# A change to a kernel

A Trainium2 kernel in raw Bass. Each change is traced through the code before it is run; then its result is given, and at the end why.

## The inputs

From the reference program:

~~~python
kernel_name = 'mk_seq_postln_d1_jaxref_r8_8682ca'
_drawn_inputs = setup_inputs
def setup_inputs(seed: int=0):
    np.random.seed(seed)
    _w = jnp.asarray
    def _L0_attn_setup():
        import jax, jax.numpy as jnp
        import numpy as np
        import math
        B, T, E = (1, 256, 128)
        H = 16
        D = E // H
        L = 64
        key = jax.random.key(seed)
        ks = jax.random.split(key, 7)
        s = lambda fan: 1.0 / math.sqrt(fan)
        return {'hidden_states': jax.random.normal(ks[0], (B, T, E), dtype=jnp.float32), 'Wq': jax.random.normal(ks[1], (E, E), dtype=jnp.float32) * s(E), 'Wk_down': jax.random.normal(ks[2], (L, E), dtype=jnp.float32) * s(E), 'Wv_down': jax.random.normal(ks[3], (L, E), dtype=jnp.float32) * s(E), 'q_to_latent': jax.random.normal(ks[4], (H, D, L), dtype=jnp.float32) * s(D), 'v_up': jax.random.normal(ks[5], (H, L, D), dtype=jnp.float32) * s(L), 'Wout': jax.random.normal(ks[6], (E, E), dtype=jnp.float32) * s(E)}
    _L0_attn_in = _L0_attn_setup()
    def _L0_ffn_setup():
        import jax, jax.numpy as jnp
        import numpy as np
        B, S, D = (4, 256, 128)
        E, H, TOP_K = (8, 256, 2)
        key = jax.random.key(seed)
        k_x, k_g, k_w1, k_w2, k_w3 = jax.random.split(key, 5)
        s_d = 1.0 / np.sqrt(D)
        s_h = 1.0 / np.sqrt(H)
        return {'x': jax.random.normal(k_x, (B, S, D), dtype=jnp.float32), 'w_gate': jax.random.normal(k_g, (D, E), dtype=jnp.float32) * s_d, 'w1': jax.random.normal(k_w1, (E, D, H), dtype=jnp.float32) * s_d, 'w3': jax.random.normal(k_w3, (E, D, H), dtype=jnp.float32) * s_d, 'w2': jax.random.normal(k_w2, (E, H, D), dtype=jnp.float32) * s_h}
    _L0_ffn_in = _L0_ffn_setup()
    _d = {'L0_attn_hidden_states': _L0_attn_in['hidden_states'], 'L0_attn_Wq': _L0_attn_in['Wq'], 'L0_attn_Wk_down': _L0_attn_in['Wk_down'], 'L0_attn_Wv_down': _L0_attn_in['Wv_down'], 'L0_attn_q_to_latent': _L0_attn_in['q_to_latent'], 'L0_attn_v_up': _L0_attn_in['v_up'], 'L0_attn_Wout': _L0_attn_in['Wout'], 'L0_ffn_w_gate': _L0_ffn_in['w_gate'], 'L0_ffn_w1': _L0_ffn_in['w1'], 'L0_ffn_w3': _L0_ffn_in['w3'], 'L0_ffn_w2': _L0_ffn_in['w2']}
    _x0 = _d['L0_attn_hidden_states']
    _d['L0_attn_hidden_states'] = jax.random.normal(jax.random.fold_in(jax.random.key(seed), 1), (16, 512, 128), dtype=_x0.dtype)
    del _x0
    return _d
def setup_inputs(seed=0):
    import zlib
    import numpy as np
    out = dict(_drawn_inputs(seed))
    spreads = {}
    factors = {}
    for name, (base, spread) in spreads.items():
        noise = np.random.default_rng([zlib.crc32(name.encode()), seed]).standard_normal(out[name].shape)
        drawn = base * np.exp(spread * noise) if base else spread * noise
        out[name] = jnp.asarray(drawn.astype(out[name].dtype))
    for name, factor in factors.items():
        out[name] = (out[name] * factor).astype(out[name].dtype)
    return out
~~~

## The kernel

This version passes the check below. Parts that the changes do not touch are left out, as marked.

~~~python
import concourse.bass as bass
from concourse import mybir
from contextlib import ExitStack
FP32 = mybir.dt.float32
BF16 = mybir.dt.bfloat16
INT32 = mybir.dt.int32
UINT32 = mybir.dt.uint32
ALU = mybir.AluOpType
ACT = mybir.ActivationFunctionType
AX = mybir.AxisListType
P = 128
NEG = -1e30
EPS = 1e-5
PARTS = 3
Q_ROWS = [(0, 0, 3), (3, 1, 2), (5, 2, 1)]
K_ROWS = [(0, 0, 3), (3, 0, 2), (5, 0, 1)]
SLOTS = 6
MAX_ROW = 96
STACK = 3
class Batch:
    def __init__(self, turns, off, count):
        self.turns, self.off, self.count = turns, off, count
        self.num = turns * STACK + off
        self.buf = off % STACK
        self.round = turns + off // STACK
    def plus(self, k):
        return Batch(self.turns, self.off + k, self.count)
    @property
    def exists(self):
        return not isinstance(self.num, int) or 0 <= self.num < self.count
def wait(eng, sem, value):
    if not isinstance(value, int) or value > 0:
        eng.wait_ge(sem, value)
def wait_apart(eng, sem, value, passed):
    if not isinstance(value, int):
        eng.wait_ge(sem, value)
        eng.sem_inc(passed, 1)
    elif value > 0:
        eng.wait_ge(sem, value)
def over_batches(eng, count, step):
    full_from, full_to = 3, count - 2
    turns = (full_to - full_from) // STACK
    for b in range(-2, full_from):
        step(Batch(0, b, count))
    if turns:
        with eng.Fori(0, turns) as i:
            for u in range(STACK):
                step(Batch(i, full_from + u, count))
    for b in range(full_from + turns * STACK, count + 2):
        step(Batch(0, b, count))
def build(nc, hidden, Wq, Wk_down, Wv_down, q_to_latent, v_up, Wout, w_gate, w1, w3, w2, out):
    B, T, E = hidden.shape
    H, D, L = q_to_latent.shape
    TT = T // P
    QUAD = 4
    QUADS = H // QUAD
    HP = QUAD // 2
    EB = 10
    MB = EB // 2
    CT = 32
    SC = float(L) ** -0.5
    X = w_gate.shape[1]
    TOP = 2
    F = w1.shape[2]
    FC = F // P
    TOKENS = B * T
    REGION = TOKENS + P
    ROW = E + 2
    SPARE = X * REGION
    JOBS = -(-(TOP * TOKENS + X * (P - 1)) // P)
    JOBS += JOBS % 2
    NOWHERE = float(4 * TOKENS)
    xs_dram = nc.dram_tensor("expert_rows", (SPARE + P, ROW), FP32, kind="Internal").ap()
    y_dram = nc.dram_tensor("expert_results", (TOP * TOKENS, E), FP32, kind="Internal").ap()
    x1_dram = nc.dram_tensor("x1", (TOKENS, E), FP32, kind="Internal").ap()
    keep = ExitStack()
    base = keep.enter_context(nc.sbuf_tensor("next_row", [P, X], FP32))
    ident = keep.enter_context(nc.sbuf_tensor("ident", [P, P], FP32))
    eps_col = keep.enter_context(nc.sbuf_tensor("eps_col", [P, 1], FP32))
    region0 = keep.enter_context(nc.sbuf_tensor("region0", [P, X], FP32))
    job_x = keep.enter_context(nc.sbuf_tensor("job_x", [1, JOBS], INT32))
    job_row = keep.enter_context(nc.sbuf_tensor("job_row", [1, JOBS], INT32))
    probs = keep.enter_context(nc.sbuf_tensor("probs", [P, 2, EB, T], FP32))
# ... lines 84 to 86 left out
    with ctx:
        def sb(name, shape, dt=FP32):
            return ctx.enter_context(nc.sbuf_tensor(name, shape, dt))
        def ps(name, shape, dt=FP32):
            return ctx.enter_context(nc.psum_tensor(name, shape, dt))
        def sem(name):
            return ctx.enter_context(nc.semaphore(name))
        def sems(name, n):
            return [sem(f"{name}{i}") for i in range(n)]
        def dram(name, shape, dt=FP32):
            return nc.dram_tensor(name, shape, dt, kind="Internal").ap()
# ... lines 98 to 112 left out
        woutT = sb("woutT", [P, E])
        x_in = sb("x_in", [P, STACK, TT, E])
        x_res = sb("x_res", [P, STACK, TT, E])
        xT = sb("xT", [P, T])
        qk_parts = [sb("q_parts", [P, PARTS, T], BF16), sb("k_parts", [P, PARTS, T], BF16)]
        qk_rest = [sb("q_rest", [P, T]), sb("k_rest", [P, T])]
        q_stack = [sb(f"q_stack{i}", [P, H, T], BF16) for i in range(STACK)]
        k_stack = [sb(f"k_stack{i}", [P, H, T], BF16) for i in range(STACK)]
        v_aug = sb("v_aug", [P, STACK, TT * H * 2 * D + CT - 2 * D])
        part_max = sb("part_max", [P, QUADS * HP, 5, 4])
        row_max = sb("row_max", [P, H, TT])
# ... lines 124 to 138 left out
        before = sb("before", [P, P], BF16)
# ... lines 140 to 170 left out
        padding = sb("padding", [P, ROW])
        values_flat = v_aug[0:1].rearrange("p s n -> p (s n)")
        probs_flat = probs[0:1, 1].rearrange("p k t -> p (k t)")
        past_end, inside, first = [a.rearrange("p (j x) -> p j x", x=X) for a in (
# ... lines 175 to 182 left out
        s_wt = sem("weight_product_done")
        s_wc = sem("weight_copied")
        s_zero = sems("stacks_cleared", STACK)
        s_vones = sem("v_ones_made")
        s_xin = sems("x_in_loaded", STACK)
        s_xres = sems("x_res_loaded", STACK)
        s_xt = sem("x_transposed")
        s_xtc = sem("xT_copied")
        s_proj = sem("q_or_k_projected")
        s_hi = sem("part0_made")
        s_mid = sem("part1_made")
        s_rest = sem("rest_made")
        s_parts = sem("parts_made")
# ... lines 196 to 234 left out
        s_rr = sem("ranks_read")
        s_ro = sem("row_step")
        s_im = sem("image_doubled")
        s_rows = sem("rows_made")
        s_sct = sem("rows_scattered")
        s_pl = sem("plan_step")
        s_padi = sem("padding_rows_known")
        s_pad = sem("padding_stored")
        s_ew = sem("expert_weights_loaded")
        WEIGHTS = 8 * 16
        def exps(b, g, k):
            return (b.num * QUADS + g) * EB + k + 1
        def maxes(b, g, k):
            return (b.num * QUADS + g) * MB + k + 1
        TRI = 6
        def quad(b, g):
            return b.num * QUADS + g
        NX = STACK
        x_dram = hidden.rearrange("b (i p) e -> b p i e", p=P)
        x1_v = x1_dram.rearrange("(b i p) e -> b p i e", p=P, i=TT)
        def clear_stacks(eng, i):
            for n, stack in enumerate((q_stack[i], k_stack[i])):
                eng.memset(stack[:].rearrange("p h t -> p (h t)").bitcast(FP32), 0.0).then_inc(s_zero[i], 1)
            eng.wait_ge(s_zero[i], 2)
            eng.memset(k_stack[i][MAX_ROW:P], 1.0).then_inc(s_zero[i], 1)
            eng.wait_ge(s_zero[i], 3)
        block = ctx.enter_context(nc.Block())
        @block.sync
        def _(sp):
            sp.dma_start(wq_nat[:], Wq).then_inc(s_w, 16)
            sp.dma_start(wout_nat[:], Wout).then_inc(s_w, 16)
            sp.dma_start(qtl_nat[:], q_to_latent.rearrange("h d l -> (h d) l")).then_inc(s_w, 16)
            sp.dma_start(wkd[:], Wk_down).then_inc(s_w, 16)
            sp.dma_start(wg[:], w_gate).then_inc(s_w, 16)
            sp.dma_start(wvd[:], Wv_down).then_inc(s_w, 16)
            sp.dma_start(vup[:, 0:H // 2], v_up[0:H // 2].rearrange("h l d -> l h d")).then_inc(s_w, 16)
            sp.dma_start(vup[:, H // 2:H], v_up[H // 2:H].rearrange("h l d -> l h d")).then_inc(s_w, 16)
            def store_parts(b, w):
                sp.wait_ge(s_parts, 2 * b.num + w + 1)
                for p in range(PARTS):
                    sp.dma_start(parts_dram[w][b.buf][p].rearrange("d h t -> h d t"), qk_parts[w][:, p, :])\
                      .then_inc(s_pst[w][b.buf], 16)
            def load_stack(b, w):
                parts, rows, stack = parts_dram[w][b.buf], (Q_ROWS, K_ROWS)[w], (q_stack, k_stack)[w][b.buf]
                sp.wait_ge(s_pst[w][b.buf], PARTS * 16 * (b.round + 1))
                sp.wait_ge(s_zero[b.buf], 3)
                wait(sp, s_sc, exps(b.plus(-STACK), QUADS - 1, EB - 1))
                for first, part, n in rows:
                    dst = stack[first * D:(first + n) * D].rearrange("p h t -> p (h t)")
                    if w == 0:
                        src = parts[part:part + 1].rearrange("o d h t -> o d (h t)").broadcast_to([n, D, H * T])
                    else:
                        src = parts[part:part + n].rearrange("o d h t -> (o d) (h t)")
                    sp.dma_start(dst, src).then_inc(s_stk[b.buf], 16)
            def step(b):
                done, prev, nxt, far = b.plus(-2), b.plus(-1), b.plus(1), b.plus(2)
                if far.exists:
                    wait(sp, s_xt, far.num - STACK + 1)
                    sp.dma_start(x_in[:, far.buf], x_dram[far.num]).then_inc(s_xin[far.buf], 16)
                if prev.exists:
                    sp.dma_start(x_res[:, prev.buf], x_dram[prev.num]).then_inc(s_xres[prev.buf], 16)
                if done.exists:
                    sp.wait_ge(s_x1, done.num + 1)
                    sp.dma_start(x1_v[done.num], image[:, :, 0, 0:E]).then_inc(s_out, 16)
                if far.exists:
                    store_parts(far, 0)
                if prev.exists:
                    sp.wait_ge(s_oc, quad(prev, QUADS - 1) + 1)
                    dst = heads_dram[prev.buf].rearrange("(g q) r t -> q r g t", q=QUAD)
                    for q in range(QUAD):
                        sp.dma_start(dst[q], heads_out[CT * q:CT * q + D + 1]).then_inc(s_hd[prev.buf], 16)
                if far.exists:
                    load_stack(far, 0)
                if prev.exists:
                    sp.wait_ge(s_hd[prev.buf], QUAD * 16 * (prev.round + 1))
                    wait(sp, s_ht, prev.num)
                    sp.dma_start(denom[:], heads_dram[prev.buf][:, D, :].rearrange("h (c t) -> h c t", c=D))\
                      .then_inc(s_nd[prev.buf], 16)
                    sp.dma_start(numer[:], heads_dram[prev.buf][:, 0:D, :]).then_inc(s_nd[prev.buf], 16)
                if far.exists:
                    store_parts(far, 1)
                    load_stack(far, 1)
                if prev.exists:
                    sp.wait_ge(s_rd, prev.num + 1)
                    sp.dma_start(recip_dram[prev.buf].rearrange("h (c t) -> h c t", c=D), rden[:])\
                      .then_inc(s_rst[prev.buf], 16)
                    sp.wait_ge(s_rst[prev.buf], 16 * (prev.round + 1))
                    sp.dma_start(rden_all[:],
                                 recip_dram[prev.buf].rearrange("h (o t) -> h o t", o=1).broadcast_to([H, D, T]))\
                      .then_inc(s_rl[prev.buf], 16)
                if nxt.exists:
                    sp.wait_ge(s_nmp, nxt.num + 1)
                    for p in range(PARTS):
                        sp.dma_start(q_stack[nxt.buf][MAX_ROW + p:MAX_ROW + p + 1].rearrange("o h (i t) -> o (h i) t", i=TT),
                                     max_parts[:, p, :]).then_inc(s_nmd[nxt.buf], 16)
            over_batches(sp, B, step)
            sp.wait_ge(s_pv, QUADS * B)
# ... lines 332 to 344 left out
        def _(pool):
# ... lines 346 to 349 left out
                               pattern=[[-1, P]], channel_multiplier=1).then_inc(s_const, 1)
            pool.affine_select(out=ahead[:], in_=ahead[:], compare_op=ALU.is_ge, fill=NEG, base=0,
                               pattern=[[0, 2], [-1, P]], channel_multiplier=1).then_inc(s_const, 1)
            pool.wait_ge(s_const, 4)
            pool.tensor_copy(ident_bf[:], ident[:]).then_inc(s_const, 1)
            pool.memset(eps_col[:], EPS).then_inc(s_const, 1)
            pool.memset(ones_bf[:], 1.0).then_inc(s_const, 1)
            pool.memset(tmp_f[:], 1.0).then_inc(s_const, 1)
            pool.iota(iota_i[:], pattern=[[1, X]], base=0, channel_multiplier=0).then_inc(s_const, 1)
            pool.iota(dest_i[:], pattern=[[P, TT], [TOKENS, TOP]], base=0, channel_multiplier=1).then_inc(s_const, 1)
            pool.wait_ge(s_const, 10)
            pool.affine_select(out=tmp_f[:], in_=tmp_f[:], compare_op=ALU.is_gt, fill=0.0, base=0,
                               pattern=[[1, P]], channel_multiplier=-1).then_inc(s_const, 1)
            pool.wait_ge(s_const, 11)
            pool.tensor_copy(before[:], tmp_f[:]).then_inc(s_const, 1)
            pool.iota(iota_ji[:], pattern=[[1, JOBS]], base=0, channel_multiplier=0).then_inc(s_const, 1)
            pool.memset(ones_x[:], 1.0).then_inc(s_const, 1)
            pool.memset(padding[:], 0.0).then_inc(s_const, 1)
            pool.wait_ge(s_const, 15)
            pool.memset(padding[:, E + 1:E + 2], NOWHERE).then_inc(s_const, 1)
            for i in range(STACK):
                pool.memset(v_aug[:, i], 1.0).then_inc(s_vones, 1)
            for i in range(1, STACK):
                clear_stacks(pool, i)
            def step(b):
                prev, far, done = b.plus(-1), b.plus(2), b.plus(-2)
                def clear_future(g, pr):
                    k, pt = 5 * pr, probs[:, g % 2]
                    full = pt[:, k:k + 2, 0:P]
                    wait_apart(pool, s_exp, exps(b, g, k + 1), s_passed_pool)
                    pool.affine_select(out=full, in_=full, compare_op=ALU.is_ge, fill=0.0, base=0,
                                       pattern=[[0, 2], [1, P]], channel_multiplier=-1).then_inc(s_tri, 1)
                    odd = pt[:, k + 2:k + 4, 0:2 * P].rearrange("p e (i t) -> p e i t", i=2)
                    wait_apart(pool, s_exp, exps(b, g, k + 3), s_passed_pool)
                    pool.affine_select(out=odd, in_=odd, compare_op=ALU.is_ge, fill=0.0, base=0,
                                       pattern=[[0, 2], [0, 2], [1, P]], channel_multiplier=-1).then_inc(s_tri, 1)
                    both = pt[:, k + 4, :].rearrange("p (e t) -> p e t", e=2)[:, :, 0:P]
                    wait_apart(pool, s_exp, exps(b, g, k + 4), s_passed_pool)
                    pool.affine_select(out=both, in_=both, compare_op=ALU.is_ge, fill=0.0, base=0,
                                       pattern=[[0, 2], [1, P]], channel_multiplier=-1).then_inc(s_tri, 1)
                def last_part(w):
                    wait_apart(pool, s_mid, 2 * far.num + w + 1, s_passed_pool)
                    pool.tensor_tensor(qk_parts[w][:, 2, :], qk_rest[w][:], qk_parts[w][:, 1, :], ALU.subtract)\
                        .then_inc(s_parts, 1)
                def scatter(tiles):
                    wait_apart(pool, s_rows, done.num + 1, s_passed_pool)
                    wait_apart(pool, s_im, done.num + 1, s_passed_pool)
                    for i in tiles:
                        for j in range(TOP):
                            pool.indirect_dma_start(
                                out=xs_dram, out_offset=bass.IndirectOffsetOnAxis(ap=row_i[:, i, j:j + 1], axis=0),
                                in_=image[:, i, j, :], in_offset=None).then_inc(s_sct, 16)
                for g in range(QUADS):
                    for pr in range(HP):
                        if b.exists:
                            clear_future(g, pr)
                        if (g, pr) in ((0, 1), (1, 0)) and far.exists:
                            last_part(g)
                        if (g, pr) == (1, 1) and done.exists:
                            wait_apart(pool, s_x1, done.num + 1, s_passed_pool)
                            pool.tensor_copy(image[:, :, 1, 0:E], image[:, :, 0, 0:E]).then_inc(s_im, 1)
                        if (g, pr) == (2, 1) and prev.exists:
                            wait_apart(pool, s_rl[prev.buf], 16 * (prev.round + 1), s_passed_pool)
                            wait_apart(pool, s_nd[prev.buf], 2 * 16 * (prev.round + 1), s_passed_pool)
                            wait_apart(pool, s_op, prev.num, s_passed_pool)
                            pool.tensor_tensor(headsT[:], numer[:], rden_all[:], ALU.mult).then_inc(s_ht, 1)
                        if g == 3 and done.exists:
                            scatter(range(TT // HP * pr, TT // HP * (pr + 1)))
            over_batches(pool, B, step)
            pool.wait_ge(s_sct, TT * TOP * 16 * B)
        @block.tensor
        def _(pe):
            pe.wait_ge(s_w, WEIGHTS)
            pe.wait_ge(s_const, 3)
            pe.transpose(misc[:, 0:P], wq_nat[:], ident[:]).then_inc(s_wt, 1)
            pe.transpose(misc[:, P:2 * P], wout_nat[:], ident[:]).then_inc(s_wt, 1)
            pe.transpose(misc[0:L, 2 * P:3 * P], qtl_nat[:], ident[:]).then_inc(s_wt, 1)
            pe.wait_ge(s_wc, 3)
            pe.matmul(misc[:, 0:P], wkd[:], qtlT[:], start=True, stop=True).then_inc(s_wt, 1)
            pe.matmul(misc[:, P:2 * P], wvd[:], vup[:].rearrange("l h d -> l (h d)"), start=True, stop=True)\
              .then_inc(s_wt, 1)
            pe.wait_ge(s_wc, 5)
            pe.wait_ge(s_wc, 5)
            def score_unit(b, g, k):
                n = exps(b, g, k)
                if k == 0 and g == 0:
                    pe.wait_ge(s_nmd[b.buf], PARTS * 16 * (b.round + 1))
                wait(pe, s_exp, n - 2)
                bank, kk, pr = score[:, k % 2], k % 5, k // 5
                ks, qs = k_stack[b.buf], q_stack[b.buf]
                R = MAX_ROW + PARTS
                def mm(c0, j, h, start):
                    return pe.matmul(bank[:, c0:c0 + T - P * j], ks[0:R, h, P * j:P * j + P], qs[0:R, h, P * j:T],
                                     start=start, stop=True, skip_group_check=True)
                h0 = QUAD * g + 2 * pr
                if kk < 2:
                    last = mm(0, 0, h0 + kk, True)
                elif kk < 4:
                    mm(0, 3, h0 + kk - 2, True)
                    last = mm(P, 1, h0 + kk - 2, False)
                else:
                    mm(0, 2, h0, True)
                    last = mm(2 * P, 2, h0 + 1, False)
                last.then_inc(s_sc, 1)
            def max_bank(b, g, k):
# ... lines 455 to 459 left out
                bank, kk, pr = maxs[:, (g * MB + k // 2) % 2, k % 2], k % 5, k // 5
                ks, qs = k_stack[b.buf], q_stack[b.buf]
                def mm(c0, i, h, start):
                    pe.matmul(bank[:, c0:c0 + P * (i + 1)], qs[0:MAX_ROW, h, P * i:P * i + P],
                              ks[0:MAX_ROW, h, 0:P * (i + 1)], start=start, stop=False, skip_group_check=True)
                def mask(cols, n):
                    return pe.matmul(cols, ident_bf[:], ahead[:, 0:n], start=False, stop=True, skip_group_check=True)
# ... lines 467 to 480 left out
            def attend(b, g, j):
# ... lines 482 to 487 left out
                for q in range(QUAD):
# ... lines 489 to 496 left out
                    else:
                        src = pt[:, 5 * pr + 2 + e, 0:P]
                    last = pe.matmul(attn[CT * q:CT * (q + 1), P * j:T], v_aug[:, b.buf, v0:v0 + CT], src,
                                     start=j == 0, stop=j == TT - 1)
                if j == TT - 1:
                    last.then_inc(s_pv, 1)
            def small(b, g, k):
                prev, nxt, far = b.plus(-1), b.plus(1), b.plus(2)
                done = b.plus(-2)
                if (g, k) == (0, 0) and far.exists:
                    pe.wait_ge(s_xin[far.buf], 16 * (far.round + 1))
                    wait(pe, s_vc, far.num)
                    wait(pe, s_nmr, b.num + 1)
                    wait(pe, s_rr, done.num)
                    wait(pe, s_res, done.num + 1)
                    for i in range(TT):
                        last = pe.transpose(misc[:, P * i:P * i + P], x_in[:, far.buf, i, :], ident[:])
                    last.then_inc(s_xt, 1)
                if (g, k) in ((0, 3), (0, 7)) and far.exists:
                    w = int(k == 7)
                    if w == 0:
                        pe.wait_ge(s_xtc, far.num + 1)
# ... lines 519 to 533 left out
                    last.then_inc(s_x1t, 1)
                if (g, k) == (1, 9) and done.exists:
                    pe.wait_ge(s_x1tc, done.num + 1)
                    for i in range(TT):
                        last = pe.matmul(misc[:, X * i:X * i + X], x1T[:, P * i:P * i + P], wg[:], start=True, stop=True)
                    last.then_inc(s_lg, 1)
                if (g, k) == (2, 7) and done.exists:
                    pe.wait_ge(s_oh, done.num + 1)
                    n = 0
                    for j in range(TOP):
                        ch = chosen_bf[:, :, j, :]
                        pe.matmul(misc[:, 0:TT * X].rearrange("p (i x) -> p i x", i=TT), before[:], ch, start=j == 0, stop=False,
                                  skip_group_check=True)
                        for s in range(1, TT):
                            pe.matmul(misc[:, s * X:TT * X].rearrange("p (i x) -> p i x", x=X), ones_bf[:], ch[:, 0:TT - s],
                                      start=False, stop=False, skip_group_check=True)
                        for i in range(TT):
                            last = pe.matmul(misc[:, TT * X:TT * X + X], ones_bf[:], ch[:, i], start=False, stop=True,
                                             skip_group_check=True)
                    last.then_inc(s_rk, 1)
                if (g, k) == (3, 2) and nxt.exists:
                    pe.wait_ge(s_rm, nxt.num + 1)
                    if far.exists:
                        pe.wait_ge(s_vc, far.num + 1)
                    wait(pe, s_rr, done.num + 1)
                    wait_apart(pe, s_res, prev.num, s_passed_pe)
                    pe.transpose(misc[0:H * TT, 0:P], row_max[:].rearrange("p h i -> p (h i)"), ident[:]).then_inc(s_nmt, 1)
                if (g, k) == (3, 6) and prev.exists:
                    if nxt.exists:
                        pe.wait_ge(s_nmr, nxt.num + 1)
                    wait(pe, s_rr, done.num + 1)
                    wait(pe, s_res, prev.num)
                    pe.wait_ge(s_ht, prev.num + 1)
                    for i in range(TT):
                        last = pe.matmul(misc[:, P * i:P * i + P], headsT[:, P * i:P * i + P], woutT[:], start=True, stop=True)
                    last.then_inc(s_op, 1)
            def step(b):
                for g in range(QUADS):
                    mb, mg = (b.plus(1), g + 1) if g + 1 < QUADS else (b.plus(2), 0)
                    pb, pg = (b, g - 1) if g else (b.plus(-1), QUADS - 1)
                    for k in range(EB):
                        if b.exists:
                            score_unit(b, g, k)
                        small(b, g, k)
                        if mb.exists:
                            max_bank(mb, mg, k)
                        if pb.exists and k % 2 and k > 1:
                            attend(pb, pg, k // 2 - 1)
            over_batches(pe, B, step)
        @block.scalar
        def _(act):
            act.preload_act_table_set("natural_log_exp_and_others")
            def step(b):
                prev, nxt, far, done = b.plus(-1), b.plus(1), b.plus(2), b.plus(-2)
                for g in range(QUADS):
                    ob, og = (b, g - 2) if g >= 2 else (b.plus(-1), g + QUADS - 2)
                    for k in range(EB):
                        if b.exists:
                            if k == 0:
                                wait(act, s_pv, quad(b, g) - 1)
                            act.wait_ge(s_sc, exps(b, g, k))
                            act.activation(probs[:, g % 2, k, :], score[:, k % 2], ACT.Exp).then_inc(s_exp, 1)
                        if (g, k) == (0, 1) and far.exists:
                            act.wait_ge(s_xt, far.num + 1)
                            wait(act, s_v, far.num)
                            act.activation(xT[:], misc[:], ACT.Copy).then_inc(s_xtc, 1)
                        if (g, k) in ((0, 7), (1, 1)) and far.exists:
                            w = g
                            act.wait_ge(s_rest, 2 * far.num + w + 1)
                            act.activation(qk_parts[w][:, 1, :], qk_rest[w][:], ACT.Copy).then_inc(s_mid, 1)
                        if (g, k) in ((0, 4), (0, 8)) and far.exists:
                            w = int(k == 8)
                            act.wait_ge(s_proj, 2 * far.num + w + 1)
                            before = far.plus(-1)
                            wait(act, s_pst[w][before.buf], PARTS * 16 * (before.round + 1))
                            act.activation(qk_parts[w][:, 0, :], misc[:], ACT.Copy).then_inc(s_hi, 1)
                        if ob.exists and k == 1 and og % 2 == 0:
                            act.wait_ge(s_pv, quad(ob, og) + 1)
                            if og == 0:
                                before = ob.plus(-1)
                                wait(act, s_hd[before.buf], QUAD * 16 * (before.round + 1))
                            act.activation(heads_out[:, og], attn[:], ACT.Copy).then_inc(s_oc, 1)
                        if (g, k) == (3, 3) and nxt.exists:
                            act.wait_ge(s_nmt, nxt.num + 1)
                            wait(act, s_nmd[b.buf], PARTS * 16 * (b.round + 1))
                            act.activation(max_parts[:, 0, :], misc[0:H * TT, 0:P], ACT.Copy, scale=-1.0).then_inc(s_nm0, 1)
                        if (g, k) == (1, 6) and done.exists:
                            act.wait_ge(s_x1t, done.num + 1)
                            act.activation(x1T[:], misc[:], ACT.Copy).then_inc(s_x1tc, 1)
                        if (g, k) == (2, 6) and done.exists:
                            act.wait_ge(s_gap, done.num + 1)
                            act.activation(odds[:], gap[:], ACT.Exp).then_inc(s_odds, 1)
                        if (g, k) == (0, 2) and done.exists:
                            act.wait_ge(s_st, 2 * (done.num + 1))
                            act.activation(log_var[:], mean_var[:, :, 1], ACT.Ln, bias=eps_col[:]).then_inc(s_ln, 1)
                            act.wait_ge(s_ln, done.num + 1)
                            act.activation(rstd[:], log_var[:], ACT.Exp, scale=-0.5).then_inc(s_rs, 1)
            act.wait_ge(s_const, 6)
            over_batches(act, B, step)
        @block.vector
        def _(dve):
            clear_stacks(dve, 0)
            for n, (dst, src, scale) in enumerate([
                (wqT[:], misc[:, 0:P], SC), (woutT[:], misc[:, P:2 * P], 1.0), (qtlT[:], misc[0:L, 2 * P:3 * P], 1.0),
                (wkT[:], misc[:, 0:P], 1.0), (wvT[:], misc[:, P:2 * P], 1.0),
            ]):
                dve.wait_ge(s_wt, 3 if n < 3 else 5)
                dve.tensor_scalar_mul(dst, src, scale).then_inc(s_wc, 1)
            dve.wait_ge(s_const, 12)
            dve.tensor_copy(iota_x[:], iota_i[:]).then_inc(s_ch, 1)
            dve.tensor_copy(dest[:].rearrange("p i j -> p (i j)"), dest_i[:]).then_inc(s_ch, 1)
            dve.wait_ge(s_ch, 2)
            dve.tensor_scalar_mul(region0[:], iota_x[:], float(REGION)).then_inc(s_ch, 1)
            dve.tensor_scalar_mul(base[:], iota_x[:], float(REGION)).then_inc(s_ch, 1)
            CHOICE, PLACE = 4, 8
            def choose(b):
                n = 4 + CHOICE * b.num
                dve.wait_ge(s_lg, b.num + 1)
                dve.tensor_copy(logits[:].rearrange("p i x -> p (i x)"), misc[:, 0:TT * X]).then_inc(s_ch, 1)
                wait_apart(dve, s_ch, n + 1, s_passed_dve)
                for i in range(TT):
                    last = dve.max(top[:, i], logits[:, i])
                last.then_inc(s_ch, 1)
                dve.wait_ge(s_ch, n + 2)
                dve.tensor_tensor(gap[:], top[:, :, 1], top[:, :, 0], ALU.subtract).then_inc(s_gap, 1)
                for i in range(TT):
                    last = dve.max_index(top_at[:, i], top[:, i], logits[:, i])
                last.then_inc(s_ch, 1)
                dve.wait_ge(s_ch, n + 3)
                dve.tensor_copy(top_f[:], top_at[:, :, 0:TOP]).then_inc(s_ch, 1)
                dve.wait_ge(s_ch, n + 4)
                dve.tensor_tensor(chosen_bf[:].rearrange("p i j x -> p (i j) x"),
                                  iota_x[:].rearrange("p (o x) -> p o x", o=1).to_broadcast([P, TT * TOP, X]),
                                  top_f[:].rearrange("p i (j o) -> p (i j) o", o=1).to_broadcast([P, TT * TOP, X]),
                                  ALU.is_equal).then_inc(s_oh, 1)
# ... lines 669 to 692 left out
            def max_unit(b, g, m):
                dve.wait_ge(s_msc, maxes(b, g, m))
                flat = part_max[:].rearrange("p a k i -> p (a k i)")
                first = (g * MB + m) * 8
                if m == 0 and g == 0:
                    wait(dve, s_rm, b.num)
                dve.tensor_reduce(flat[:, first:first + 8],
                                  maxs[:, (g * MB + m) % 2].rearrange("p c (i t) -> p (c i) t", t=P), AX.X, ALU.max)\
                   .then_inc(s_mx, 1)
            def step(b):
                prev, nxt, far, done = b.plus(-1), b.plus(1), b.plus(2), b.plus(-2)
                for g in range(QUADS):
                    mb, mg = (b.plus(1), g + 1) if g + 1 < QUADS else (b.plus(2), 0)
                    ob, og = (b, g - 2) if g >= 2 else (b.plus(-1), g + QUADS - 2)
                    for m in range(MB):
                        if mb.exists:
                            max_unit(mb, mg, m)
                        if ob.exists and m == 0 and og % 2 == 1:
                            dve.wait_ge(s_pv, quad(ob, og) + 1)
                            dve.tensor_copy(heads_out[:, og], attn[:]).then_inc(s_oc, 1)
                        if (g, m) in ((0, 2), (0, 4)) and far.exists:
                            w = int(m == 4)
                            dve.wait_ge(s_hi, 2 * far.num + w + 1)
                            dve.tensor_tensor(qk_rest[w][:], misc[:], qk_parts[w][:, 0, :], ALU.subtract).then_inc(s_rest, 1)
                        if (g, m) == (1, 1) and far.exists:
                            dve.wait_ge(s_v, far.num + 1)
                            dve.wait_ge(s_vones, far.buf + 1)
                            wait(dve, s_pv, quad(far.plus(-STACK), QUADS - 1) + 1)
                            v_rows = v_aug[:, far.buf, 0:TT * H * 2 * D].rearrange("p (n d) -> p n d", d=2 * D)
                            dve.tensor_copy(v_rows[:, :, 0:D], misc[:].rearrange("p (n d) -> p n d", d=D))\
                               .then_inc(s_vc, 1)
                        if (g, m) == (2, 1) and done.exists:
                            choose(done)
                        if (g, m) == (2, 4) and done.exists:
                            place(done)
                        if (g, m) == (1, 4) and prev.exists:
                            dve.wait_ge(s_nd[prev.buf], 2 * 16 * (prev.round + 1))
                            dve.reciprocal(rden[:], denom[:]).then_inc(s_rd, 1)
                        if (g, m) == (3, 4) and prev.exists:
                            dve.wait_ge(s_op, prev.num + 1)
                            dve.wait_ge(s_xres[prev.buf], 16 * (prev.round + 1))
                            resid = x_res[:, prev.buf]
                            dve.tensor_tensor(resid.rearrange("p i e -> p (i e)"), misc[:],
                                              resid.rearrange("p i e -> p (i e)"), ALU.add).then_inc(s_res, 1)
                            dve.wait_ge(s_res, prev.num + 1)
                            for i in range(TT):
                                last = dve.bn_stats(stats[:, i], resid[:, i])
                            last.then_inc(s_st, 1)
                            wait_apart(dve, s_st, 2 * prev.num + 1, s_passed_dve)
                            for i in range(TT):
                                last = dve.bn_aggr(mean_var[:, i], stats[:, i])
                            last.then_inc(s_st, 1)
                        if (g, m) == (0, 3) and done.exists:
                            dve.wait_ge(s_rs, done.num + 1)
# ... lines 747 to 751 left out
                            last.then_inc(s_x1, 1)
                        if (g, m) == (3, 2) and nxt.exists:
                            dve.wait_ge(s_nm0, nxt.num + 1)
                            dve.scalar_tensor_tensor(out=max_rest[:], in0=misc[0:H * TT, 0:P], scalar=-1.0,
                                                     in1=max_parts[:, 0, :], op0=ALU.mult, op1=ALU.subtract).then_inc(s_nmr, 1)
                            dve.wait_ge(s_nmr, nxt.num + 1)
                            dve.tensor_copy(max_parts[:, 1, :], max_rest[:]).then_inc(s_nm1, 1)
                            dve.wait_ge(s_nm1, nxt.num + 1)
                            dve.tensor_tensor(max_parts[:, 2, :], max_rest[:], max_parts[:, 1, :], ALU.subtract)\
                               .then_inc(s_nmp, 1)
                    if g == 2 and nxt.exists:
                        pm = part_max[:]
                        dve.wait_ge(s_mx, maxes(nxt, QUADS - 1, MB - 1))
                        wait(dve, s_nmt, nxt.num)
                        rm = row_max[:].rearrange("p (a e) i -> p a e i", e=2)
                        dve.tensor_reduce(rm[:, :, :, 3], pm[:, :, 0:2, :], AX.X, ALU.max)
# ... lines 768 to 772 left out
            def link(ins):
                done[0] += 1
                ins.then_inc(s_pl, 1)
                dve.wait_ge(s_pl, done[0])
            def along(ap):
                return ap.rearrange("p (o x) -> p o x", o=1).to_broadcast([1, JOBS, X])
            def across(ap):
                return ap.rearrange("p (j o) -> p j o", o=1).to_broadcast([1, JOBS, X])
# ... lines 781 to 808 left out
def experts(nc, B, T, E, X, F, ROW, SPARE, JOBS, xs_dram, y_dram, x1_dram, out,
            job_x, job_row, w13, w2s, ident, eps_col):
    TT = T // P
    TOP = 2
    FC = F // P
    TOKENS = B * T
    XR = 8
    YR = 8
    TR = 4
    AHEAD = 2
    ctx = ExitStack()
    with ctx:
        def sb(name, shape, dt=FP32):
            return ctx.enter_context(nc.sbuf_tensor(name, shape, dt))
        def ps(name, shape, dt=FP32):
            return ctx.enter_context(nc.psum_tensor(name, shape, dt))
        def sem(name):
            return ctx.enter_context(nc.semaphore(name))
        def sems(name, n):
            return [sem(f"{name}{i}") for i in range(n)]
# ... lines 829 to 835 left out
        RB = 4
        NB = 8
# ... lines 838 to 852 left out
        s_x = sems("rows_loaded", XR)
        s_xt = sem("rows_transposed")
        s_xc = sem("rowsT_copied")
        s_h = sem("hidden_ready")
# ... lines 857 to 877 left out
        o_v = out.rearrange("b (i p) e -> b p i e", p=P)
        def over_jobs(eng, step, lead, lag):
            lo, hi = 2 * XR, JOBS - XR
            for n in range(-lead, lo):
                step(n, n % XR)
            with eng.Fori(0, (hi - lo) // XR) as i:
                for u in range(XR):
                    step(i * XR + lo + u, u)
            for n in range(lo + (hi - lo) // XR * XR, JOBS + lag):
                step(n, n % XR)
        def is_job(n):
            return not isinstance(n, int) or 0 <= n < JOBS
        block = ctx.enter_context(nc.Block())
        @block.sync
        def _(sp):
            def step(n, u):
                if is_job(n):
                    wait(sp, s_yc, n - XR + 1)
                    row = sp.value_load(job_row[0:1, bass.ds(n, 1)], min_val=0, max_val=SPARE)
                    sp.dma_start(rows[:, u, :], xs_dram[bass.ds(row, P), :]).then_inc(s_x[u], 16)
                if isinstance(n, int) and n < 2 * XR:
                    for b in range(n, B, 2 * XR):
                        sp.dma_start(xa[:, b], x_v[b]).then_inc(s_xa, 16)
            over_jobs(sp, step, 0, 0)
            for u in range(YR):
                sp.wait_ge(s_sc[u], 16 * len(range(u, JOBS, YR)))
            for b in range(B):
                wait(sp, s_a1, b - NB + 1)
                for j in range(TOP):
                    sp.dma_start(ya[:, b % NB, j], y_v[j, b]).then_inc(s_l[b % NB], 16)
            for b in range(B):
                sp.wait_ge(s_f, b + 1)
                sp.dma_start(o_v[b], fin[:, b % RB]).then_inc(s_o[b % RB], 16)
            for u in range(RB):
                sp.wait_ge(s_o[u], 16 * len(range(u, B, RB)))
        @block.gpsimd
        def _(pool):
            def step(n, u):
                if is_job(n):
                    wait_apart(pool, s_yc, n + 1, s_passed_pool)
                    wait_apart(pool, s_to, n + 1, s_passed_pool)
                    pool.indirect_dma_start(out=y_dram, out_offset=bass.IndirectOffsetOnAxis(ap=res_to[:, u:u + 1], axis=0),
                                            in_=res[:, u, :], in_offset=None, bounds_check=TOP * TOKENS - 1,
                                            oob_is_err=False).then_inc(s_sc[u], 16)
            over_jobs(pool, step, 0, 0)
            for b in range(B):
                pool.wait_ge(s_l[b % NB], TOP * 16 * (b // NB + 1))
                wait(pool, s_a2, b - RB + 1)
                pool.tensor_tensor(yy[:, b % RB], ya[:, b % NB, 0], ya[:, b % NB, 1], ALU.add).then_inc(s_a1, 1)
        @block.tensor
        def _(pe):
            loaded = {}
            def expert_of(n, u, k):
                if not isinstance(n, int) and u == 0 and k == 0:
                    loaded.clear()
                key = n + k if isinstance(n, int) else ("turn", u + k)
                if key not in loaded:
                    loaded[key] = pe.value_load(job_x[0:1, bass.ds(n + k, 1)], min_val=0, max_val=X - 1)
                return loaded[key]
            def step(n, u):
                v = u % 2
                ahead, back, back2 = n + AHEAD, n - 1, n - 2
                if is_job(ahead):
                    a = (u + AHEAD) % XR
                    pe.wait_ge(s_x[a], rounds(ahead, a))
                    wait(pe, s_xc, ahead - 1)
                    pe.transpose(psX[:, a % 2, 0:P], rows[:, a, 0:E], ident[:]).then_inc(s_xt, 1)
                if is_job(n):
                    x = expert_of(n, u, 0)
                    pe.wait_ge(s_xc, n + 1)
                    wait(pe, s_m, n - 1)
                    pe.matmul(psH[:, v, :], rowsT[:, u % TR, :], w13[:, bass.ds(x, 1), :].rearrange("p o f -> p (o f)"),
                              start=True, stop=True).then_inc(s_h, 1)
                if is_job(back2):
                    x2 = expert_of(n, u, -2)
                if is_job(n + 1) and (isinstance(n, int) or u + 1 < XR):
                    expert_of(n, u, 1)
                if is_job(back):
                    pe.wait_ge(s_m, back + 1)
                    wait(pe, s_hc, back - 1)
                    for c in range(FC):
                        last = pe.transpose(psT[:, 1 - v, P * c:P * c + P], hid[:, 1 - v, P * c:P * c + P], ident[:])
                    last.then_inc(s_ht, 1)
                if is_job(back2):
                    pe.wait_ge(s_hc, back2 + 1)
                    wait(pe, s_yc, back2 - 1)
                    for c in range(FC):
                        last = pe.matmul(psY[:, v, 0:E], hidT[:, v, c, :], w2s[:, bass.ds(x2, 1), c, :].rearrange("p o e -> p (o e)"),
                                         start=c == 0, stop=c == FC - 1)
                    last.then_inc(s_y, 1)
            def rounds(n, u):
                if isinstance(n, int):
                    return 16 * (n // XR + 1)
                return (n - (u % XR)) * (16 // XR) + 16
            over_jobs(pe, step, AHEAD, 2)
        @block.scalar
        def _(act):
            act.preload_act_table(ACT.Silu)
            def step(n, u):
                v = u % 2
                ahead, back2 = n + AHEAD, n - 2
                if is_job(ahead):
                    a = (u + AHEAD) % XR
                    act.wait_ge(s_xt, ahead + 1)
                    wait(act, s_h, ahead - TR + 1)
                    act.activation(rowsT[:, a % TR, :], psX[:, a % 2, 0:P], ACT.Copy).then_inc(s_xc, 1)
                if is_job(n):
                    act.wait_ge(s_h, n + 1)
                    wait(act, s_m, n - 1)
                    act.activation(gate[:, v, :], psH[:, v, 0:F], ACT.Silu).then_inc(s_g, 1)
                if is_job(back2):
                    w = (u - 2) % YR
                    act.wait_ge(s_y, back2 + 1)
                    if not isinstance(back2, int) or back2 >= YR:
                        act.wait_ge(s_sc[w], rounds(back2, w) - 16)
                    act.activation(res[:, w, :], psY[:, v, 0:E], ACT.Copy, scale=rows[:, w, E:E + 1]).then_inc(s_yc, 1)
            def rounds(n, u):
                if isinstance(n, int):
                    return 16 * (n // YR + 1)
                return (n - (u % YR)) * (16 // YR) + 16
            over_jobs(act, step, AHEAD, 2)
            act.preload_act_table_set("natural_log_exp_and_others")
            def scale(b):
                act.wait_ge(s_mv, b + 1)
                act.activation(log_var[:, b % RB], mean_var[:, b % RB, :, 1], ACT.Ln, bias=eps_col[:]).then_inc(s_lg, 1)
                act.wait_ge(s_lg, b + 1)
                act.activation(rstd[:, b % RB], log_var[:, b % RB], ACT.Exp, scale=-0.5).then_inc(s_rs, 1)
            def normalize(b):
                act.wait_ge(s_sh, b + 1)
                if b >= RB:
                    act.wait_ge(s_o[b % RB], 16 * (b // RB))
                for i in range(TT):
                    last = act.activation(fin[:, b % RB, i], tot[:, b % RB, i], ACT.Identity, bias=shift[:, b % RB, i:i + 1],
                                          scale=rstd[:, b % RB, i:i + 1])
                last.then_inc(s_f, 1)
            for b in range(B):
                scale(b)
                if b:
                    normalize(b - 1)
            normalize(B - 1)
        @block.vector
        def _(dve):
            def step(n, u):
                v = u % 2
                back = n - 1
                if is_job(n):
                    w = u % YR
                    if not isinstance(n, int) or n >= YR:
                        dve.wait_ge(s_sc[w], rounds(n, w) - 16)
                    dve.wait_ge(s_h, n + 1)
                    dve.tensor_copy(res_to[:, w:w + 1], rows[:, u, E + 1:E + 2]).then_inc(s_to, 1)
                    dve.wait_ge(s_g, n + 1)
                    wait(dve, s_ht, n - 1)
                    dve.tensor_tensor(hid[:, v, :], gate[:, v, :], psH[:, v, F:2 * F], ALU.mult).then_inc(s_m, 1)
                if is_job(back):
                    dve.wait_ge(s_ht, back + 1)
                    wait(dve, s_y, back - 1)
                    dve.tensor_copy(hidT[:, 1 - v].rearrange("p c t -> p (c t)"), psT[:, 1 - v, 0:F]).then_inc(s_hc, 1)
            def rounds(n, u):
                if isinstance(n, int):
                    return 16 * (n // YR + 1)
                return (n - (u % YR)) * (16 // YR) + 16
            over_jobs(dve, step, 0, 1)
            def total(b):
                dve.wait_ge(s_a1, b + 1)
                wait(dve, s_f, b - RB + 1)
                dve.tensor_tensor(tot[:, b % RB], xa[:, b], yy[:, b % RB], ALU.add).then_inc(s_a2, 1)
                dve.wait_ge(s_a2, b + 1)
                for i in range(TT):
                    last = dve.bn_stats(stats[:, i], tot[:, b % RB, i])
                last.then_inc(s_st, 1)
                dve.wait_ge(s_st, b + 1)
                for i in range(TT):
                    last = dve.bn_aggr(mean_var[:, b % RB, i], stats[:, i])
                last.then_inc(s_mv, 1)
            def shift_of(b):
                dve.wait_ge(s_rs, b + 1)
                dve.scalar_tensor_tensor(out=shift[:, b % RB], in0=mean_var[:, b % RB, :, 0], scalar=-1.0, in1=rstd[:, b % RB],
                                         op0=ALU.mult, op1=ALU.mult).then_inc(s_sh, 1)
            dve.wait_ge(s_xa, 16 * B)
            for b in range(B):
                total(b)
                if b:
                    shift_of(b - 1)
            shift_of(B - 1)
_INS = ["L0_attn_hidden_states", "L0_attn_Wq", "L0_attn_Wk_down", "L0_attn_Wv_down", "L0_attn_q_to_latent",
        "L0_attn_v_up", "L0_attn_Wout", "L0_ffn_w_gate", "L0_ffn_w1", "L0_ffn_w3", "L0_ffn_w2"]
def kernel(**inputs):
# ... lines 1066 to 1070 left out
    for name in _INS:
        a = _np.ascontiguousarray(inputs[name])
        arrays[f"in_{name}_dram"] = a
        args.append(nc.dram_tensor(f"in_{name}_dram", a.shape, mybir.dt.from_np(a.dtype), kind="ExternalInput").ap())
    shape = inputs[_INS[0]].shape
    out = nc.dram_tensor("out_dram", shape, FP32, kind="ExternalOutput").ap()
# ... lines 1077 to 1080 left out
~~~

## The check

Each version is built for the chip and then run in the instruction-level simulator with its race detector on. The run must end, and the outputs must be finite and agree with the reference within bounds. A version can fail by a data race, a semaphore race, a deadlock, NaN or inf, wrong values, a read of memory that it has not written, or a refusal by the build. The simulator fills memory that was never written with NaN and refuses most reads of bytes that still belong to an earlier tile.

## Change 1, to the kernel above

~~~diff
--- before.py
+++ after.py
@@ -38,7 +38,7 @@
     elif value > 0:
         eng.wait_ge(sem, value)
 def over_batches(eng, count, step):
-    full_from, full_to = 3, count - 2
+    full_from, full_to = 3, count - 3
     turns = (full_to - full_from) // STACK
     for b in range(-2, full_from):
         step(Batch(0, b, count))
@@ -252,15 +252,17 @@
         NX = STACK
         x_dram = hidden.rearrange("b (i p) e -> b p i e", p=P)
         x1_v = x1_dram.rearrange("(b i p) e -> b p i e", p=P, i=TT)
+        BF16_ONES = 1.0 + 0x3F80 / 2 ** 23
         def clear_stacks(eng, i):
-            for n, stack in enumerate((q_stack[i], k_stack[i])):
-                eng.memset(stack[:].rearrange("p h t -> p (h t)").bitcast(FP32), 0.0).then_inc(s_zero[i], 1)
+            for stack in (q_stack[i], k_stack[i]):
+                eng.memset(stack[0:MAX_ROW].rearrange("p h t -> p (h t)").bitcast(FP32), 0.0).then_inc(s_zero[i], 1)
             eng.wait_ge(s_zero[i], 2)
-            eng.memset(k_stack[i][MAX_ROW:P], 1.0).then_inc(s_zero[i], 1)
+            eng.memset(k_stack[i][MAX_ROW:P].rearrange("p h t -> p (h t)").bitcast(FP32), BF16_ONES).then_inc(s_zero[i], 1)
             eng.wait_ge(s_zero[i], 3)
         block = ctx.enter_context(nc.Block())
         @block.sync
         def _(sp):
+            sp.dma_start(x_in[:, 0], x_dram[0]).then_inc(s_xin[0], 16)
             sp.dma_start(wq_nat[:], Wq).then_inc(s_w, 16)
             sp.dma_start(wout_nat[:], Wout).then_inc(s_w, 16)
             sp.dma_start(qtl_nat[:], q_to_latent.rearrange("h d l -> (h d) l")).then_inc(s_w, 16)
@@ -288,9 +290,10 @@
                     sp.dma_start(dst, src).then_inc(s_stk[b.buf], 16)
             def step(b):
                 done, prev, nxt, far = b.plus(-2), b.plus(-1), b.plus(1), b.plus(2)
-                if far.exists:
-                    wait(sp, s_xt, far.num - STACK + 1)
-                    sp.dma_start(x_in[:, far.buf], x_dram[far.num]).then_inc(s_xin[far.buf], 16)
+                coming = b.plus(3)
+                if coming.exists:
+                    wait(sp, s_xt, coming.num - STACK + 1)
+                    sp.dma_start(x_in[:, coming.buf], x_dram[coming.num]).then_inc(s_xin[coming.buf], 16)
                 if prev.exists:
                     sp.dma_start(x_res[:, prev.buf], x_dram[prev.num]).then_inc(s_xres[prev.buf], 16)
                 if done.exists:
@@ -367,12 +370,11 @@
             pool.memset(padding[:], 0.0).then_inc(s_const, 1)
             pool.wait_ge(s_const, 15)
             pool.memset(padding[:, E + 1:E + 2], NOWHERE).then_inc(s_const, 1)
-            for i in range(STACK):
-                pool.memset(v_aug[:, i], 1.0).then_inc(s_vones, 1)
-            for i in range(1, STACK):
-                clear_stacks(pool, i)
+            clear_stacks(pool, 0)
             def step(b):
                 prev, far, done = b.plus(-1), b.plus(2), b.plus(-2)
+                if isinstance(b.num, int) and 0 < far.num < STACK:
+                    clear_stacks(pool, far.num)
                 def clear_future(g, pr):
                     k, pt = 5 * pr, probs[:, g % 2]
                     full = pt[:, k:k + 2, 0:P]
@@ -428,7 +430,6 @@
             pe.matmul(misc[:, 0:P], wkd[:], qtlT[:], start=True, stop=True).then_inc(s_wt, 1)
             pe.matmul(misc[:, P:2 * P], wvd[:], vup[:].rearrange("l h d -> l (h d)"), start=True, stop=True)\
               .then_inc(s_wt, 1)
-            pe.wait_ge(s_wc, 5)
             pe.wait_ge(s_wc, 5)
             def score_unit(b, g, k):
                 n = exps(b, g, k)
@@ -551,7 +552,7 @@
                             last = pe.matmul(misc[:, TT * X:TT * X + X], ones_bf[:], ch[:, i], start=False, stop=True,
                                              skip_group_check=True)
                     last.then_inc(s_rk, 1)
-                if (g, k) == (3, 2) and nxt.exists:
+                if (g, k) == (3, 3) and nxt.exists:
                     pe.wait_ge(s_rm, nxt.num + 1)
                     if far.exists:
                         pe.wait_ge(s_vc, far.num + 1)
@@ -632,7 +633,8 @@
             over_batches(act, B, step)
         @block.vector
         def _(dve):
-            clear_stacks(dve, 0)
+            for i in range(STACK):
+                dve.memset(v_aug[:, i], 1.0).then_inc(s_vones, 1)
             for n, (dst, src, scale) in enumerate([
                 (wqT[:], misc[:, 0:P], SC), (woutT[:], misc[:, P:2 * P], 1.0), (qtlT[:], misc[0:L, 2 * P:3 * P], 1.0),
                 (wkT[:], misc[:, 0:P], 1.0), (wvT[:], misc[:, P:2 * P], 1.0),
@@ -723,7 +725,7 @@
                                .then_inc(s_vc, 1)
                         if (g, m) == (2, 1) and done.exists:
                             choose(done)
-                        if (g, m) == (2, 4) and done.exists:
+                        if (g, m) == (3, 0) and done.exists:
                             place(done)
                         if (g, m) == (1, 4) and prev.exists:
                             dve.wait_ge(s_nd[prev.buf], 2 * 16 * (prev.round + 1))
~~~

### Trace

1. The diff, in order.
 - `over_batches`: `full_to` becomes `count - 3`.
 - `clear_stacks`: zeros only rows 0:96 of `q_stack[i]` and `k_stack[i]`, and fills `k_stack[i][96:128]` through an FP32 bitcast with `BF16_ONES`; `s_zero[i]`.
 - Sync: `x_in[:, 0]` is loaded before the weights (`s_xin[0]`); in `step` the load moves from `far` (b+2) to `coming` (b+3).
 - Pool prologue: the `v_aug` memsets go; only stack 0 is cleared there, and stacks 1 and 2 are cleared inside `step`.
 - Tensor: one of two equal `s_wc` waits goes; the `row_max` transpose into `misc` moves from (3, 2) to (3, 3).
 - Vector: `clear_stacks(dve, 0)` goes; the `v_aug` memsets come (`s_vones`); `place(done)` moves from (2, 4) to (3, 0).

2. Loop bounds, B = 16. Before: (14 - 3) // 3 = 3 turns. After: (13 - 3) // 3 = 3 turns. The loop covers b = 3..11 either way and the tail covers 12..17. In the loop `exists` is always true for a symbolic `num`, so `coming` must stay below 16: its maximum is 11 + 3 = 14. In the tail b = 12 gives 15, and b = 13 gives 16, which is skipped. All 16 batches are loaded once: 0 ahead, then 1 at b = -2, up to 15 at b = 12.

3. Can the earlier load overwrite an `x_in` slot still being read? `wait(sp, s_xt, coming.num - STACK + 1)` asks for b + 1.
 - b = -2 and -1: values -1 and 0, no wait, slots 1 and 2, both fresh.
 - b = 0: batch 3 into slot 0, waits `s_xt` >= 1, raised by the last transpose of batch 0. Matmuls complete in program order by the Trainium skill's TensorE page, so the increment covers all four transposes.
 - Middle, i = 1, u = 0 (b = 6): batch 9, slot 0, `s_xt` >= 7, so batch 6 has been read.

 Tensor transposes batch b in its step b - 2, needing only `s_xin` of batch b, issued at sync step b - 3. No circular wait arises. Each slot's earlier DMA was waited on in full before its transposes, so two DMAs never share one `s_xin` count in flight. `Batch(0,-2).plus(3)` has off 1, buf 1, round 0; batch 3 has round 1, and tensor waits 16 * 2 = 32 on slot 0: preload 16 plus 16. The counts agree.

4. The ones pattern. 1.0 is 0x3F800000 and adding 0x3F80 / 2**23 sets the mantissa to 0x3F80: 0x3F803F80, exact in fp32. Both halves are 0x3F80, bf16 1.0. Shape: 32 partitions by 16 * 512 / 2 = 4096 words. The rearranged run is contiguous and its start is word aligned; the same rearrange and bitcast chain was already built on the whole stack. Partition 96 is a quadrant start.

5. Are any uncleared `q_stack` rows read? Rows 96:128 of `q_stack` are no longer zeroed. `score_unit` reads `qs[0:R]` with R = 99, and `max_bank` reads 0:96. Rows 96, 97, 98 arrive by the `max_parts` DMAs, and `pe.wait_ge(s_nmd[b.buf], PARTS * 16 * (b.round + 1))` precedes the first score of each batch. Rows 99:128 have no printed reader. For k, rows 96:99 hold ones. Rows 48:96 are still zero, as the stack DMAs fill 6 * 8 = 48 rows.

6. Ordering of the clears. Pool clears 0 before its steps, 1 at b = -1 and 2 at b = 0; the condition is false at b = -2 (`far.num` 0) and from b = 1 on. Each reaches `s_zero[i]` = 3 with pool as its only incrementer. `load_stack` waits for 3 before its DMAs, and `store_parts` or `s_nmd` stores touching that stack come later on sync. Could pool's step -1 clear be stuck behind something sync must do? Pool step -2 ends after two `last_part` calls, waiting `s_mid` 1 and 2, which come from the scalar engine's work on batch 0; sync's `load_stack(0)` needs only `s_zero[0]`, already issued. At b = 0 the clear of stack 2 precedes every wait of that step. The chain only runs forward. The stack-side wait in `max_bank` is left out; it is unchanged, and `s_nmd` also follows `s_zero` on sync.

7. `v_aug` memsets on vector: 4 * 16 * 16 + 16 = 1040 fp32 per slot, three increments of `s_vones`. The reader is `dve.wait_ge(s_vones, far.buf + 1)` before the copy over columns 0:D of each group, so the same-engine overwrite waits for completion. The padding and ones columns reach tensor through `s_vc`, raised after that wait. The attend waits are partly left out and unchanged.

8. Removing `clear_stacks(dve, 0)` removes its own waits on `s_zero[0]` only. Vector's following copies wait `s_wt`. The doubled `s_wc` wait leaves one copy with the same value.

9. Can tensor at (3, 3) deadlock? Its waits: `s_rm` nxt + 1, raised after vector's g == 2 block; `s_vc` from (1, 1); `s_rr` done + 1, now produced in `place` at vector (3, 0); `s_res` prev.num, from the preceding step. Vector reaching (3, 0) needs `max_unit(b+2, 0, 0)`, the product of `max_bank` at k = 0 and 1, both issued by tensor before (3, 3); and `s_pv` for (b, 1), finished in tensor's g = 2. `place` needs the ranks at tensor (2, 7) and presumably `odds`, made by scalar at (2, 6). All precede.

 At the old place (3, 2) the k = 0, 1 banks were also already issued, so the shift costs nothing in order. `place` is partly left out; nothing printed that feeds it comes from after (3, 0).

10. Followers of the transpose. Scalar (3, 3) runs its exp first, needing score 3, issued just before `small`; then it waits `s_nmt`. Tensor's next score, k = 4, needs exp 2, and k = 5 needs exp 3, done before that wait. Vector (3, 2) first takes `max_unit` m = 2 (k = 4, 5), then `s_nm0`. Tensor (3, 6) waits `s_nmr`, whose only needs are k <= 5 and scalar (3, 3). No cycle.

11. Does anything write `misc` between the ranks and the delayed read in `place`? After (2, 7) the printed writers are (3, 3) and (3, 6), and both wait `s_rr` done + 1. With `nxt` absent (b = 15, 16), (3, 6) holds it. At b = 17 neither runs and no tensor write follows in these steps. The bank is therefore not shared by write and read at once.

12. Pool's scatter at g == 3 waits `s_rows` done + 1, now later. Vector at (3, 0) needs `s_pv` of (b, 1), hence pool's masks of g = 1, passed earlier; not those of (3, 1). Row buffers: `choose` of the next batch runs a step later on the same queue, after `place`, as before. Whether `place` waits on the earlier scatter sits in unprinted lines that are unchanged.

13. Weighing. No fault was found. The riskiest new dependency is `s_rr` being awaited at tensor (3, 3) with `place` at vector (3, 0); it closes because `max_bank` k = 0, 1 and the (2, 7) ranks precede it. The riskiest access is the uncleared `q_stack` tail, closed by `ks[0:R]`/`qs[0:R]` with R = 99 and the `s_nmd` wait. A pass is forecast, with residual doubt over the hidden `place` lines.

Verdict before the run: it passes the check (chance of passing: 87 in 100).

### Result

The version passed the check.

## Why change 1 passed

A near version failed with a data race:

~~~text
RaceCondition: Serialization hazard (Pool instruction with Q7 core 0 writing SBUF partitions 96-111 then Pool instruction with Q7 core 6 writing SBUF partitions 96-111): the earlier instruction is Pool instruction #24 and engine Pool is only synchronized with Pool instructions through #23 when the current instruction issues; two Q7 cores both reading, or both writing, the same 16 SBUF partitions at the same time can corrupt data and hang the Pool engine (seen on trn2 hardware). Make the Pool engine wait for the earlier instruction's completion before it issues the current one.
Earlier instruction:
[cut]
~~~

From that version to this one:

~~~diff
--- before.py
+++ after.py
@@ -259,4 +259,5 @@
             eng.wait_ge(s_zero[i], 2)
             eng.memset(k_stack[i][MAX_ROW:P].rearrange("p h t -> p (h t)").bitcast(FP32), BF16_ONES).then_inc(s_zero[i], 1)
+            eng.wait_ge(s_zero[i], 3)
         block = ctx.enter_context(nc.Block())
         @block.sync
~~~

The easiest place to break was the end of `clear_stacks` on Pool. Its last memset writes `k_stack[i][MAX_ROW:P]`, 32 partitions from 96. The settled fact is that a Pool instruction's cores are counted from the operand's start partition, so core 0 writes 96-111 there. A 128-partition Pool instruction starting at 0 uses core 6 for 96-111.

`eng.wait_ge(s_zero[i], 3)` is that barrier: the 96-start memset raises the count to 3, and Pool issues nothing further until it has completed. The near version lacks only this line, and its message names core 0 then core 6 on 96-111, with Pool synchronized only through #23 while the earlier instruction is #24. The part of the message that is shown does not name the operands. Likely the pair is the 96-start memset and the next Pool compute in `step`, the `last_part` subtract on `qk_parts`, whose `s_mid` wait orders scalar work and not the memset.

In the kernel before the change, the same wait stood before the next stack's whole-height memset.

On a chip. No chip run of this version is shown, and a pass in the simulator leaves that open.

The trace in hindsight. Step 6 came closest: it counted `s_zero[i]` to 3 on Pool, but used it only to order sync's DMAs. The trace never asked which Q7 cores write partitions 96-111, so the risk that the near version exposes stayed unexamined; step 4 stopped at "Partition 96 is a quadrant start". Step 6 is false in "`load_stack(0)` needs only `s_zero[0]`": the function also waits `s_pst[w][b.buf]` for PARTS * 16 * 1 = 48. Step 6 is also false in having `store_parts` touch the stack and come later: it stores `qk_parts` to `parts_dram`, and each call precedes the `load_stack` of the same batch and `w` on sync. Step 3 is false in "needing only `s_xin` of batch b": those transposes also wait on `s_vc`, `s_nmr`, `s_rr` and `s_res`. The other recounted numbers hold. The doubt in steps 9 and 12 over the hidden `place` lines is settled for the simulator by the pass; the `max_bank` wait in step 6 also rested on left-out lines.

To carry over. When a Pool memset starting at partition 96 is followed on Pool by an instruction starting at 0 that also writes the same partitions, check that a wait for the memset's completion or an explicit drain stands between them, since different Q7 cores serve those partitions.
